# A change to a kernel

A Trainium2 kernel in Tile. Each change is traced through the code before it is run; then its result is given, and at the end why.

## The inputs

The reference program's inputs, by name, type and shape:

~~~text
L0_attn_x: float32 [2, 2048, 256]
L0_attn_qkv_w: float32 [256, 768]
L0_attn_qkv_b: float32 [768]
L0_attn_out_w: float32 [256, 256]
L0_attn_out_b: float32 [256]
L0_ffn_g1: float32 [256]
L0_ffn_be1: float32 [256]
L0_ffn_mix_w: float32 [256, 256]
L0_ffn_mix_b: float32 [256]
L0_ffn_g2: float32 [256]
L0_ffn_be2: float32 [256]
L0_ffn_router_w: float32 [256, 8]
L0_ffn_w1: float32 [8, 256, 1024]
L0_ffn_b1: float32 [8, 1024]
L0_ffn_w2: float32 [8, 1024, 256]
L0_ffn_b2: float32 [8, 256]
~~~

## The kernel

This version passes the check below. Parts that the changes do not touch are left out, as marked.

~~~python
from contextlib import ExitStack
from heapq import heappop, heappush
import concourse.bass as bass
import concourse.tile as tile
from concourse import mybir
from concourse._compat import with_exitstack
from concourse.masks import make_identity
F32 = mybir.dt.float32
F32R = mybir.dt.float32r
I32 = mybir.dt.int32
AF = mybir.ActivationFunctionType
ALU = mybir.AluOpType
AX = mybir.AxisListType
PSUM = bass.MemoryType.PSUM
P = 128
B, S, D = 2, 2048, 256
H, HD = 16, 16
G = 4
F, E = 1024, 8
NTB = B * S // 512
TPB = S // 512
NFC = F // P
EPS = 1e-5
TILE = 256
NEARLY = -(-(2 * (B * S - 512) - E * (TILE - 1)) // TILE)
NWHOLE = -(-(2 * B * S - E * (TILE - 1)) // TILE)
NHALF = (2 * B * S + E * (P - 1)) // P - 2 * NWHOLE
NTILE = NWHOLE + NHALF
NAFTER = 1
ROOM = B * S + TILE
LIST = E * ROOM + (E - 1) * TILE
BIG = 3.0e38
HIGH = -4096
ROW_BV, ROW_OB, ROW_G1, ROW_BE1, ROW_MB = range(5)
COL_BQK, COL_BSW, COL_G2, COL_BE2, COL_B1 = 0, 8, 16, 18, 20
N_COLS = COL_B1 + E * NFC
CST_COS, CST_SIN, CST_ONE, CST_SEL, CST_REV = 0, 8, 16, 24, 28
N_CST = CST_REV + E
# ... lines 39 to 55 left out
):
# ... lines 57 to 60 left out
    cp = ctx.enter_context(tc.tile_pool(name="cp", bufs=1))
    ident = cp.tile([P, P], F32, name="ident")
    make_identity(nc, ident)
    wide_rows = cp.tile([P, 2, D], F32, name="wide_rows")
    rows_sb = cp.tile([P, 5, 2], F32, name="rows_sb")
    cols_sb = cp.tile([P, N_COLS], F32, name="cols_sb")
    cst_sb = cp.tile([P, N_CST], F32, name="cst_sb")
    tri = cp.tile([P, P], F32, name="tri")
    ones = cp.tile([P, P], F32, name="ones")
    order_i = cp.tile([P, NTILE], I32, name="order_i")
    order = cp.tile([P, NTILE], F32, name="order")
    after = cp.tile([P, E, NAFTER], F32, name="after")
    base = cp.tile([P, E], F32, name="base")
    tok = cp.tile([P, NTB * 4], I32, name="tok")
    seen = cp.tile([P, E], F32, name="seen")
    lp = ctx.enter_context(tc.tile_pool(name="lists", bufs=1, space=bass.MemoryType.DRAM))
    x_list = lp.tile([LIST, D + 2], F32, name="x_list")
    acc = lp.tile([B * S + P, D], F32, name="acc")
    accv = acc[0 : B * S].rearrange("(n i p) d -> n p i d", p=P, i=4)
    none = cp.tile([P, D + 2], F32, name="none")
    none_i = cp.tile([P, 1], I32, name="none_i")
    filled: list = []
    placed: list = []
    def wait_for(ins, others):
        for other in others:
            tc.add_manual_dep(
                ins,
                other.name,
                mybir.DependencyInfo(mybir.DependencyClass.Sync, mybir.DependencyReason.DATA),
                reason="rows of the lists",
            )
    def op_mul(eng, out, a, k, op, b):
        if eng is nc.vector:
            eng.scalar_tensor_tensor(out, a, k, b, op, ALU.mult)
        else:
            t = cp.tile(list(a.shape), F32, name="op_mul", tag=f"op_mul{a.shape[1:]}")
            eng.tensor_single_scalar(t, a, k, op)
            eng.tensor_mul(out, t, b)
    def rsqrt(r, v, q, eng):
        nc.vector.tensor_single_scalar(
            q.bitcast(I32), v.bitcast(I32), 1, ALU.logical_shift_right
        )
        nc.vector.tensor_scalar(
            r.bitcast(I32), q.bitcast(I32), -1.0, float(0x5F3759DF), ALU.mult, ALU.add
        )
        nc.vector.tensor_scalar_mul(v, v, -0.5)
        for _ in range(3):
            eng.tensor_mul(q, r, r)
            eng.tensor_mul(q, q, v)
            op_mul(eng, r, q, 1.5, ALU.add, r)
    bp = ctx.enter_context(tc.tile_pool(name="chain", bufs=1))
    ps_mx = ctx.enter_context(tc.tile_pool(name="ps_mx", bufs=3, space=PSUM))
    with ExitStack() as actx:
        ep = actx.enter_context(tc.tile_pool(name="early", bufs=1))
        ap_ = actx.enter_context(tc.tile_pool(name="attn", bufs=1))
        dp = actx.enter_context(tc.tile_pool(name="stacks", bufs=1, space=bass.MemoryType.DRAM))
        ps_sc = actx.enter_context(tc.tile_pool(name="ps_sc", bufs=4, space=PSUM))
        ps_av = actx.enter_context(tc.tile_pool(name="ps_av", bufs=1, space=PSUM))
        wqk = ep.tile([P, 2, 2, H, HD], F32, name="wqk")
        wv = ep.tile([P, 2, H, HD], F32, name="wv")
        ow = bp.tile([P, 2, D], F32, name="ow")
        mixw = bp.tile([P, 2, D], F32, name="mixw")
        rw = bp.tile([P, 2, E], F32, name="rw")
        bqk = ep.tile([P, 2, 2], F32, name="bqk")
        vt: list = []
        def make_values():
            pool = ap_ if vt else ep
            t = pool.tile([P, 16, 17 * H + 16], F32, name=f"vt{len(vt)}")
            nc.gpsimd.memset(t[:, :, 17 * H :], 0.0)
            nc.gpsimd.memset(
                t[:, :, 0 : 17 * H].rearrange("p k (h c) -> p k h c", c=17)[:, :, :, HD:], 1.0
            )
            vt.append(t)
        mt = [ap_.tile([P, 4, P], F32, name=f"mt{i}", tag=f"mt{i}") for i in range(2)]
        sel = [ap_.tile([P, P], F32R, name=f"sel{i}", tag=f"sel{i}") for i in range(2)]
        x_in: dict = {}
        def load_x(b, tb):
            n = b * TPB + tb
            pool, tag, bufs = (ap_, f"km{tb % 2}", 3) if b == 0 else (ep, "x_in", 1)
            x_in[b, tb] = pool.tile([P, 4, D], F32, name=f"x_in_{n}", tag=tag, bufs=bufs)
            return nc.sync.dma_start(out=x_in[b, tb], in_=xv[n]).ins
        ET = mybir.EngineType
        IN_ORDER = {ET.PE, ET.Activation, ET.DVE, ET.SP}
        with tc.tile_pool(name="wraw", bufs=1) as wp, tc.manual_schedule(engines=IN_ORDER):
            wr = bp.tile([P, 2, H, 3, HD], F32, name="wr", tag="zx", bufs=1)
            cs = wp.tile([P, 2, H, 8], F32, name="cs")
            nc.sync.dma_start(out=cst_sb, in_=cst)
            nc.scalar.dma_start(
                out=cs.rearrange("p a h d -> p (a h d)"), in_=rope.partition_broadcast(P)
            )
            load_x(0, 0)
            nc.scalar.dma_start(
                out=wr.rearrange("p c h t d -> p c (h t d)"),
                in_=qkv_w.rearrange("(c p) n -> p c n", p=P),
            )
            nc.sync.dma_start(out=cols_sb, in_=cols)
            def rotate(eng, s):
                ins = []
                for c in range(2):
                    u1, u2 = wr[:, c, :, s, 0:8], wr[:, c, :, s, 8:16]
                    for dst, a, b_, op in (
                        (wqk[:, c, s, :, 0:8], u1, u2, ALU.subtract),
                        (wqk[:, c, s, :, 8:16], u2, u1, ALU.add),
                    ):
                        t1 = wp.tile([P, H, 8], F32, name="t1", tag=f"t1_{s}", bufs=2)
                        t2 = wp.tile([P, H, 8], F32, name="t2", tag=f"t2_{s}", bufs=2)
                        ins.append(eng.tensor_mul(t1, a, cs[:, 0]).ins)
                        eng.tensor_mul(t2, b_, cs[:, 1])
                        eng.tensor_tensor(dst, t1, t2, op)
                return ins
            for i in range(2):
                nc.gpsimd.memset(mt[i], 0.0)
            dense = bp.tile([P, 4, HD], F32, name="dense", tag="comb", bufs=1)
            nc.vector.tensor_copy(dense, ident.rearrange("p (j r) -> p j r", r=32)[:, :, 0:HD])
            dense = dense.rearrange("p j d -> p (j d)")
            rotate(nc.gpsimd, 1)
            make_values()
            nc.gpsimd.memset(none, 0.0)
            nc.gpsimd.iota(none_i, pattern=[[0, 1]], base=B * S, channel_multiplier=1)
# ... lines 180 to 194 left out
            after_i = bp.tile([P, E, NAFTER], I32, name="after_i", tag="after_i", bufs=1)
            nc.gpsimd.iota(after_i, pattern=[[ROOM, E], [P, NAFTER]], base=0, channel_multiplier=1)
            nc.gpsimd.tensor_copy(after, after_i)
            nc.gpsimd.iota(tok, pattern=[[P, NTB * 4]], base=0, channel_multiplier=1)
            nc.gpsimd.memset(seen, 0.0)
            turned_ = rotate(nc.vector, 0)
            for tb in range(1, TPB):
                wait_for(load_x(0, tb), turned_[:1])
            t3 = bp.tile([P, 2, G], F32, name="t3", tag="rest", bufs=1)
            t4 = bp.tile([P, 2, G], F32, name="t4", tag="both", bufs=1)
            for s in range(2):
                nc.vector.tensor_mul(
                    t3[:, s],
                    cols_sb[:, COL_BQK + 4 * s : COL_BQK + 4 * s + 4],
                    cst_sb[:, CST_COS : CST_COS + 4],
                )
                nc.vector.tensor_mul(
                    t4[:, s],
                    cols_sb[:, COL_BSW + 4 * s : COL_BSW + 4 * s + 4],
                    cst_sb[:, CST_SIN : CST_SIN + 4],
                )
            nc.vector.tensor_add(t3, t3, t4)
        def make_sel():
            for p in range(2):
                t5 = ap_.tile([P, 1], F32, name="t5", tag="t5", bufs=2)
                nc.vector.tensor_add(
                    t5, ident[:, 2 * p : 2 * p + 1], ident[:, 2 * p + 1 : 2 * p + 2]
                )
                for at in (64 + 2 * p, 65 + 2 * p):
                    nc.vector.tensor_add(t5, t5, ident[:, at : at + 1])
                nc.vector.tensor_copy(sel[p], t5.to_broadcast([P, P]))
        def dense_bias():
            ps = ps_sc.tile([P, 4], F32, name="ps_bqk", tag="sc")
            for gl in range(2):
                nc.tensor.matmul(
                    ps[64 * gl : 64 * gl + 64, :],
                    lhsT=dense,
                    rhs=t3.rearrange("p s (hh gl) -> p gl (s hh)", gl=2)[:, gl],
                    start=True,
                    stop=True,
                )
            nc.vector.tensor_copy(bqk.rearrange("p s hh -> p (s hh)"), ps)
        visits = [(b, qb, g) for b in range(B) for qb in range(TPB) for g in range(G)]
        NSTEP = len(visits) * 16
        AHEAD = 18
        now = [0]
        todo: list = [[], []]
        count = [0]
        def later(steps, fn, cost=0.0, urgent=False):
            count[0] += 1
            heappush(todo[0 if urgent else 1], (now[0] + steps, count[0], cost, fn))
        def work(budget):
            for heap in todo:
                while heap and heap[0][0] <= now[0] and budget > 0:
                    _, _, cost, fn = heappop(heap)
                    fn()
                    budget -= cost
        held: set = set()
        def holding(name, fn, *args):
            if name in held:
                later(1, lambda: holding(name, fn, *args))
            else:
                held.add(name)
                fn(*args)
        leading = [True]
        def bank(name, *shape):
            if leading[0]:
                return ps_sc.tile([P, *shape], F32, name=name, tag="sc")
            return ps_mx.tile([P, *shape], F32, name=name, tag="mx")
        xT: dict = {}
        stores: list = []
        stack: dict = {}
        km: dict = {}
        qm: dict = {}
        mrow: dict = {}
        def prep_x(b, tb, c):
            if c == 0:
                xT[b, tb] = ep.tile([P, 2, 512], F32, name=f"xT_{b}_{tb}", tag="xT", bufs=4)
            ps = bank("ps_x", 512)
            for i in range(4):
                nc.tensor.transpose(
                    ps[:, i * P : (i + 1) * P], x_in[b, tb][:, i, c * P : (c + 1) * P], ident
                )
            nc.scalar.copy(xT[b, tb][:, c, :], ps)
        def qk_parts(b, tb, s, hh):
            first = leading[0]
            at_once = first and hh == 0 and (s == 1 or tb == 0)
            full, hi = (
                ap_.tile([P, 512], F32, name=k, tag="ex", bufs=8)
                if first and hh == 0 and s == 1
                else ep.tile([P, 512], F32, name=k, tag=k, bufs=2)
                for k in ("full", "hi")
            )
            ps = bank("ps_qk", 512)
            def product(c):
                nc.tensor.matmul(
                    ps,
                    lhsT=wqk[:, c, s, 8 * hh : 8 * hh + 8, :].rearrange("p h d -> p (h d)"),
                    rhs=xT[b, tb][:, c, :],
                    start=(c == 0),
                    stop=(c == 1),
                )
                if c == 1:
                    nc.scalar.activation(full, ps, AF.Identity, bias=bqk[:, s, hh : hh + 1])
            def split():
                nc.vector.tensor_single_scalar(
                    hi.bitcast(I32), full.bitcast(I32), HIGH, ALU.bitwise_and
                )
                lo = full
                (nc.vector if at_once else nc.gpsimd).tensor_sub(lo, full, hi)
                name = f"st_{b}_{tb}_{s}_{hh}"
                t = dp.tile([8, HD, 4, 512], F32, name=name, tag=name)
                stack[b, tb, s, hh] = t
                parts = (hi, lo, hi, lo) if s == 0 else (hi, hi, lo, lo)
                for pair in range(2 if at_once else 0):
                    to = km[0][pair][:, tb * 512 : (tb + 1) * 512] if s else qm[0][pair]
                    to = to.bitcast(F32).rearrange("(h d r) s -> r (h d) s", d=HD, r=4)
                    for r, part in enumerate(parts):
                        (nc.sync, nc.gpsimd)[r % 2].dma_start(
                            out=to[r], in_=part[32 * pair : 32 * pair + 32, :]
                        )
                def store():
                    for r, part in enumerate(parts):
                        (nc.sync if first else nc.gpsimd).dma_start(
                            out=t[:, :, r].rearrange("h d s -> (h d) s"), in_=part
                        )
                if at_once:
                    stores.append(store)
                else:
                    store()
            return lambda: product(0), lambda: product(1), split
        def prep_qk(b, tb, s, hh):
            first, second, split = qk_parts(b, tb, s, hh)
            first()
            second()
            if leading[0]:
                split()
            else:
                later(1, split)
        def prep_v(b, kt, n=2):
            ps = bank("ps_v", n, D)
            for i in range(n):
                k = kt % 4 + i
                for c in range(2):
                    nc.tensor.matmul(
                        ps[:, i, :],
                        lhsT=xT[b, kt // 4][:, c, k * P : (k + 1) * P],
                        rhs=wv[:, c].rearrange("p h d -> p (h d)"),
                        start=(c == 0),
                        stop=(c == 1),
                    )
            nc.scalar.copy(
                vt[b][:, kt : kt + n, 0 : 17 * H].rearrange("p k (h c) -> p k h c", c=17)[
                    :, :, :, 0:HD
                ],
                ps.rearrange("p k (h d) -> p k h d", d=HD),
            )
        def load_stack(dst, b, tb, s, g, pair):
            at = 4 * (g % 2) + 2 * pair
            nc.sync.dma_start(
                out=dst.bitcast(F32),
                in_=stack[b, tb, s, g // 2][at : at + 2].rearrange("h d r s -> (h d r) s"),
            )
        def load_k(w):
            b, _, g = visits[w]
            km[w] = [
                ap_.tile([P, S], F32R, name=f"km_{w}_{pair}", tag=f"km{pair}", bufs=3)
                for pair in range(2)
            ]
            for tb in range(TPB if w else 0):
                for pair in range(2):
                    load_stack(km[w][pair][:, tb * 512 : (tb + 1) * 512], b, tb, 1, g, pair)
        def load_q(w):
            b, qb, g = visits[w]
            qm[w] = []
            for pair in range(2):
                t = ap_.tile([P, 512], F32R, name=f"qm_{w}_{pair}", tag=f"qm{pair}", bufs=3)
                qm[w].append(t)
                if w:
                    load_stack(t, b, qb, 0, g, pair)
        pm: dict = {}
        def maxima(t, half):
            w, kt = divmod(t, 16)
            i = 2 * kt + half
            qt, kb, pair = i // 8, (i // 2) % 4, i % 2
            if w == 0:
                qt, kb = kb, qt
            if i == 0:
                pm[w] = ap_.tile([P, 4, 4, 4], F32, name=f"pm_{w}", tag="pm", bufs=2)
            ps = [ps_mx.tile([P, 512], F32, name="ps_mx", tag="mx") for _ in range(2)]
            for j in range(2):
                r = slice(64 * j, 64 * j + 64)
                nc.tensor.matmul(
                    ps[j],
                    lhsT=qm[w][pair][r, qt * P : (qt + 1) * P],
# ... lines 390 to 399 left out
        def maxima_done(w):
            m = mt[w % 2]
            nm = ap_.tile([P, 4, 4], F32, name="nm", tag="nm", bufs=2)
            nc.vector.tensor_reduce(nm, pm.pop(w), AX.X, ALU.max, negate=True)
            def part(t, low):
                return t.rearrange("p i (j k l) -> p i k j l", j=2, l=2)[:, :, 0:2, :, low]
            nmv = nm.rearrange("p i (k j) -> p i k j", j=2)
# ... lines 407 to 410 left out
            def rows_of():
                ps = bank("ps_m", 512)
                for i in range(4):
                    nc.tensor.transpose(ps[:, i * P : (i + 1) * P], m[:, i, :], ident)
                t = ap_.tile([P, 512], F32R, name=f"mrow_{w}", tag="mrow", bufs=2)
                nc.scalar.copy(t, ps)
                mrow[w] = t
            later(2, rows_of, 0.5, urgent=True)
        def scores(w, kt, pair):
            sc = [ps_sc.tile([P, 512], F32, name="ps_sc", tag="sc") for _ in range(2)]
            for j in range(2):
                r = slice(64 * j, 64 * j + 64)
                nc.tensor.matmul(
                    sc[j],
                    lhsT=km[w][pair][r, kt * P : (kt + 1) * P],
                    rhs=qm[w][pair][r, :],
                    start=True,
                    stop=False,
                )
            for j in range(2):
                r = slice(64 * j, 64 * j + 64)
                nc.tensor.matmul(
                    sc[j], lhsT=sel[pair][r, :], rhs=mrow[w][r, :], start=False, stop=True
                )
            out = []
            for j in range(2):
                ex = ap_.tile([P, 512], F32, name="ex", tag="ex", bufs=8)
                nc.scalar.activation(ex, sc[j], AF.Exp, scale=0.25)
                out.append(ex)
            return out
        av_of: dict = {}
        otok: dict = {}
        def values(w, kt, exs):
            b, _, g = visits[w]
            if kt == 0:
                av_of[w] = ps_av.tile([P, 512], F32, name=f"av_{w}", tag="av")
            av = av_of[w]
            for h in range(4):
                at = 17 * (4 * g + h)
                nc.tensor.matmul(
                    av[32 * h : 32 * h + 32, :],
                    lhsT=vt[b][:, kt, at : at + 32],
                    rhs=exs[h],
                    start=(kt == 0),
                    stop=(kt == 15),
                )
            if kt == 15:
                attn_out(w)
        def attn_out(w):
            b, qb, g = visits[w]
            av = av_of.pop(w)
            avs = bp.tile([P, 512], F32, name="avs", tag="avs", bufs=2)
            nc.scalar.copy(avs, av)
            if g == 0:
                otok[b, qb] = bp.tile([P, 4, D], F32, name=f"otok_{b}_{qb}", tag="otok", bufs=1)
            def divide():
# ... lines 467 to 470 left out
                rd = bp.tile([P, 4, 4], F32, name="rd", tag="rd", bufs=2)
# ... lines 472 to 484 left out
            later(1, divide, 0.5, urgent=True)
        def turned(src, dst, c, scale, bias, name):
            ps = bank(name, 512)
            for i in range(4):
                nc.tensor.transpose(ps[:, i * P : (i + 1) * P], src(i, c), ident)
            if scale is None:
                nc.scalar.activation(dst[:, c, :], ps, AF.Identity, bias=bias(c))
            else:
                nc.scalar.activation(dst[:, c, :], ps, AF.Identity, bias=bias(c), scale=scale(c))
        def small(name, *shape):
            return bp.tile([P, *shape], F32, name=name, tag=name, bufs=1)
        def two_products(name, turned_in, w, k, sum_, mv):
# ... lines 497 to 508 left out
            def moments(i):
                st = bp.tile([P, 6], F32, name="st", tag="st", bufs=3)
                nc.vector.bn_stats(st, sum_[:, i, :])
                nc.vector.bn_aggr(mv[:, i, :], st)
# ... lines 513 to 515 left out
        def residual(b, qb):
            n = b * TPB + qb
            xres[n] = bp.tile([P, 4, D], F32, name=f"xr_{n}", tag="xr", bufs=2)
            nc.sync.dma_start(out=xres[n], in_=xv[n])
            nc.gpsimd.tensor_add(
                xres[n], xres[n], wide_rows[:, 0:1, :].to_broadcast([P, 4, D])
            )
        def block(b, qb):
# ... lines 524 to 527 left out
            oT = bp.tile([P, 2, 512], F32, name=f"oT_{n}", tag="fT", bufs=1)
# ... lines 529 to 542 left out
            def project(k):
                two_products("ps_p", oT, ow, k, xr, mv)
                if k == 1:
                    later(3, lambda: norms(n, xr, mv, eng, pitch, gap))
            for k in range(2):
                later(3 + 2 * pitch * k, lambda k=k: project(k), 2.0)
        def norms(n, xr, mv, eng, pitch, gap):
            z = bp.tile([P, 4, D], F32, name=f"z_{n}", tag="zx", bufs=1)
            x2 = bp.tile([P, 4, D], F32, name=f"x2_{n}", tag="x2", bufs=1)
            nT = bp.tile([P, 2, 512], F32, name=f"nT_{n}", tag="fT", bufs=1)
            mv2 = small("mv2", 4, 2)
            def normalize():
# ... lines 555 to 563 left out
                def scaled(i):
                    nc.scalar.activation(
                        z[:, i, :],
                        xr[:, i, :],
                        AF.Identity,
                        bias=nb[:, i : i + 1],
                        scale=r2[:, i : i + 1],
                    )
                def rest():
                    for i in range(4):
                        first(i)
                    nc.gpsimd.tensor_add(x2, xr, wide_rows[:, 1:2, :].to_broadcast([P, 4, D]))
                def first(i):
                    eng.tensor_scalar(
                        xr[:, i, :],
                        xr[:, i, :],
                        mv[:, i, 0:1],
                        r1[:, i : i + 1],
                        ALU.subtract,
                        ALU.mult,
                    )
# ... lines 585 to 602 left out
            def mix(k):
                two_products("ps_mix", nT, mixw, k, x2, mv2)
                if k == 1:
                    later(3, lambda: lists(n, xr, x2, mv2, eng, gap))
            normalize()
        def lists(n, xr, x2, mv, eng, gap):
            zx = bp.tile([P, 2, 4, D + 2], F32, name=f"zx_{n}", tag="zx", bufs=1)
            n2T = bp.tile([P, 2, 512], F32, name=f"n2T_{n}", tag="fT", bufs=1)
# ... lines 611 to 615 left out
                def scaled(i):
                    nc.scalar.activation(
                        zx[:, 0, i, 0:D],
                        x2[:, i, :],
                        AF.Identity,
                        bias=nb[:, i : i + 1],
                        scale=r[:, i : i + 1],
                    )
                def rest():
                    nc.gpsimd.tensor_add(xr, xr, x2)
                    nc.gpsimd.tensor_copy(zx[:, 0, :, D].bitcast(I32), tok[:, 4 * n : 4 * n + 4])
                    nc.gpsimd.tensor_copy(zx[:, 1, :, 0 : D + 1], zx[:, 0, :, 0 : D + 1])
# ... lines 628 to 664 left out
            def done():
                queue = nc.gpsimd if n == NTB - 1 else nc.sync
                queue.dma_start(out=accv[n], in_=xr)
                held.discard("chain")
            make_rows()
        def choose(lg, comb, n, zx, eng, then):
            NH = 4
            rev = cst_sb[:, CST_REV : CST_REV + E].unsqueeze(1).to_broadcast([P, NH, E])
            def wide(t):
                return t.unsqueeze(2).to_broadcast([P, NH, E])
            def first_max(src, one, tag):
                m, k = small(f"m{tag}", NH), small(f"k{tag}", NH)
                nc.vector.tensor_reduce(m, src, AX.X, ALU.max)
                nc.vector.tensor_tensor(one, src, wide(m), ALU.is_equal)
                nc.vector.tensor_mul(one, one, rev)
                nc.vector.tensor_reduce(k, one, AX.X, ALU.max)
                nc.vector.tensor_tensor(one, one, wide(k), ALU.is_equal)
                return m
            def over_experts(dst, src):
                if eng is nc.vector:
                    nc.vector.tensor_reduce(dst, src, AX.X, ALU.add)
                    return
                half = small("half", NH, E // 2)
                eng.tensor_add(half, src[:, :, 0:4], src[:, :, 4:8])
                eng.tensor_add(half[:, :, 0:2], half[:, :, 0:2], half[:, :, 2:4])
                eng.tensor_add(dst, half[:, :, 0], half[:, :, 1])
            one = [small(f"one{k}", NH, E) for k in range(2)]
            rest, both = small("rest", NH, E), small("both", NH, E)
            top = first_max(lg, one[0], "1")
            def second():
                nc.vector.scalar_tensor_tensor(rest, one[0], -BIG, lg, ALU.mult, ALU.add)
                first_max(rest, one[1], "2")
                eng.tensor_add(both, one[0], one[1])
                nc.vector.tensor_sub(rest, lg, wide(top))
                nc.scalar.activation(rest, rest, AF.Exp)
                later(1 if eng is nc.vector else 2, places, 0.3)
            def places():
# ... lines 702 to 723 left out
                at_i = bp.tile([P, 2, NH], I32, name="at_i", tag="at_i", bufs=2)
# ... lines 725 to 749 left out
        def fill_after():
            at = bp.tile([P, E, NAFTER], F32, name="places_after", tag="after", bufs=1)
            at_i = bp.tile([P, E, NAFTER], I32, name="after_i", tag="after_i", bufs=1)
            nc.gpsimd.tensor_add(at, after, seen.unsqueeze(2).to_broadcast([P, E, NAFTER]))
            nc.gpsimd.tensor_copy(at_i, at)
            def fill(e):
                for k in range(NAFTER):
                    ins = nc.gpsimd.indirect_dma_start(
                        out=x_list,
                        out_offset=bass.IndirectOffsetOnAxis(ap=at_i[:, e, k : k + 1], axis=0),
                        in_=none,
                        in_offset=None,
                    ).ins
                    tc.declare_no_dep(ins, group="lists", reason="after the rows of all tokens")
                    tc.add_to_no_dep_group("lists", ins)
                    wait_for(ins, recent[-1:])
                    filled.append(ins)
            for e in range(E):
# ... lines 768 to 770 left out
        taken = cp.tile([1, E + 1], F32, name="taken")
        def tile_list(n, size, short, last_list):
# ... lines 773 to 775 left out
            work_ = bp.tile([1, 1024], F32, name="tiles", tag="fT", bufs=1)
            def row(*shape):
                k, at = 1, room[0]
                for d in shape:
                    k *= d
                room[0] += k
                t = work_[:, at : at + k]
                return t if len(shape) == 1 else t.rearrange("p (a b) -> p a b", b=shape[1])
# ... lines 784 to 813 left out
            nc.vector.tensor_scalar(
                d, tiles, -1.0, float(ROOM // size), ALU.mult, ALU.add
            )
            which, start = row(n), row(n)
            if others:
                nc.vector.tensor_add(d, d, taken[:, 1:])
                nc.vector.tensor_sub(d, d, taken[:, 0:E])
            nc.vector.tensor_reduce(which, past, AX.X, ALU.add)
            nc.vector.tensor_mul(past, past, d.unsqueeze(1).to_broadcast([1, n, E]))
            nc.vector.tensor_reduce(start, past, AX.X, ALU.add)
            nc.vector.tensor_add(start, start, order[0:1, 0:n])
            if others:
                nc.vector.tensor_scalar_add(start, start, taken[:, 0:1])
            nc.vector.tensor_scalar_min(which, which, float(E - 1))
            k = len(lists_of)
            which_i = cp.tile([1, n], I32, name=f"which_{k}")
            start_i = cp.tile([1, n], I32, name=f"start_{k}")
            nc.vector.tensor_copy(which_i, which)
            nc.vector.tensor_copy(start_i, start)
            lists_of.append((which_i, start_i))
            if not last_list:
                nc.vector.tensor_sub(cnt, tiles, last)
                nc.vector.tensor_scalar(cnt, cnt, float(n), 0.0, ALU.add, ALU.max)
                nc.vector.tensor_tensor(cnt, cnt, tiles, ALU.min)
                if not others:
                    nc.vector.memset(taken, 0.0)
                nc.vector.tensor_add(taken[:, 0:E], taken[:, 0:E], cnt)
        def early_tiles():
            tile_list(NEARLY, TILE, TILE - 1, False)
        def other_tiles():
            tile_list(NWHOLE - NEARLY, TILE, TILE - 1, False)
            nc.vector.tensor_scalar_mul(taken, taken, float(TILE // P))
            tile_list(NHALF, P, 0, True)
        def no_tokens():
            ins = nc.sync.dma_start(
                out=x_list[E * ROOM :].rearrange("(a p) w -> p a w", p=P),
                in_=none.unsqueeze(1).to_broadcast([P, (LIST - E * ROOM) // P, D + 2]),
            )
            filled.append(ins.ins)
        def load_rest():
            for j, k in enumerate((ROW_OB, ROW_MB)):
                nc.sync.dma_start(
                    out=wide_rows[:, j, :], in_=rows[k * D : (k + 1) * D].partition_broadcast(P)
                )
            with nc.allow_non_contiguous_dma(reason="small vectors to columns"):
                nc.sync.dma_start(out=rows_sb, in_=rows_col)
            nc.sync.dma_start(out=ow, in_=out_w.rearrange("(c p) n -> p c n", p=P))
            nc.sync.dma_start(out=mixw, in_=mix_w.rearrange("(c p) n -> p c n", p=P))
            nc.sync.dma_start(out=rw, in_=router_w.rearrange("(c p) e -> p c e", p=P))
            for c in range(2):
                at = slice(c * P, (c + 1) * P)
                nc.gpsimd.tensor_add(mixw[:, c, at], mixw[:, c, at], ident)
        def small_steps(at, items):
            for fn, cost, *args in items:
                later(at, lambda fn=fn, args=args: fn(*args), cost)
                at += 2 if cost > 1 else 1
        def qk_items(b, tb, which):
            return [(prep_qk, 2.0, b, tb, s, hh) for s, hh in which]
        def v_items(b, tb):
            return [(prep_v, 2.0, b, kt) for kt in range(4 * tb, 4 * tb + 4, 2)]
        make_values()
        with tc.manual_schedule(engines=IN_ORDER):
            load_q(0)
            load_k(0)
            for tb in range(TPB - 1):
                for c in range(2):
                    prep_x(0, tb, c)
                if tb == 0:
                    first, second, split = qk_parts(0, 0, 0, 0)
                    first()
                    dense_bias()
                    second()
                    split()
                prep_qk(0, tb, 1, 0)
                if tb == 0:
                    for c in range(2):
                        nc.scalar.copy(wv[:, c], wr[:, c, :, 2, :])
            make_sel()
            late_q = [(TPB - 2, 1), (TPB - 1, 0), (TPB - 1, 1)]
            pieces: list = [("x", TPB - 1, c) for c in range(2)] + [("qk", TPB - 1, 1, 0)]
            more = [("qk", tb, 1, 1) for tb in range(TPB)]
            more += [("qk", tb, 0, hh) for tb in range(TPB) for hh in range(2) if (tb, hh) not in late_q][1:]
            for kt in range(16):
                if kt % 2 == 0:
                    pieces.append(more.pop(0))
                pieces.append(("v", kt))
            assert not more
            soon: list = []
            def piece():
                for item in list(soon):
                    item[0] -= 1
                    if item[0] <= 0:
                        soon.remove(item)
                        item[1]()
                if not pieces:
                    return
                item = pieces[0]
                if item[0] == "qk":
                    _, *which = pieces.pop(0)
                    first, second, split = qk_parts(0, *which)
                    pieces.insert(0, ("fn", second, split))
                    first()
                elif item[0] == "fn":
                    _, second, split = pieces.pop(0)
                    second()
                    soon.append([2, split])
                elif item[0] == "x":
                    prep_x(0, *pieces.pop(0)[1:])
                else:
                    prep_v(0, pieces.pop(0)[1], 1)
            now[0] = 0
            for k, (tb, hh) in enumerate(late_q):
                small_steps(12 + 2 * k, qk_items(0, tb, ((0, hh),)))
            for tb, at in enumerate((38, 52, 104, 168)):
                later(at - 6, lambda tb=tb: load_x(1, tb))
                small_steps(at, [(prep_x, 0.5, 1, tb, c) for c in range(2)])
                small_steps(
                    at + 3,
                    qk_items(1, tb, ((1, 0), (1, 1), (0, 0), (0, 1))) + v_items(1, tb),
                )
            for w in range(2, len(visits)):
                later(16 * w - AHEAD - 10, lambda w=w: load_k(w))
                later(16 * w - AHEAD - 6, lambda w=w: load_q(w))
            later(8, load_rest)
            later(36, lambda: nc.sync.dma_start(out=acc[B * S :], in_=none[:, 0:D]))
            later(37, no_tokens)
            def max_step(t, half):
                if t < NSTEP:
                    maxima(t, half)
            for t in range(AHEAD):
                now[0] = t - AHEAD
                if t == 8:
                    load_q(1)
                    load_k(1)
                elif 2 <= t < 7:
                    stores.pop(0)()
                for half in range(2):
                    max_step(t, half)
                    piece()
                work(1.0)
            assert not pieces and not soon and not stores
            leading[0] = False
            before = None
            for t in range(NSTEP):
                now[0] = t
                w, kt = divmod(t, 16)
                exs = scores(w, kt, 0) + scores(w, kt, 1)
                max_step(t + AHEAD, 0)
                work(1.0)
                if before is not None:
                    values(*before)
                max_step(t + AHEAD, 1)
                before = (w, kt, exs)
            values(*before)
            now[0] = NSTEP
    wtp = ctx.enter_context(tc.tile_pool(name="weights", bufs=1))
    kp = ctx.enter_context(tc.tile_pool(name="ffn", bufs=1))
    ps_h = ctx.enter_context(tc.tile_pool(name="ps_h", bufs=2, space=PSUM))
    ps_y = ctx.enter_context(tc.tile_pool(name="ps_y", bufs=2, space=PSUM))
    ps_t = ctx.enter_context(tc.tile_pool(name="ps_t", bufs=1, space=PSUM))
    x_tiles = [x_list.rearrange("(t s p) w -> t p s w", p=P, s=k) for k in (1, 2)]
    w1v = w1.rearrange("e (c p) f -> e p c f", p=P)
    w2v = w2.rearrange("e (k p) d -> e p k d", p=P)
    b1v = cols[:, COL_B1:].rearrange("p (e k) -> e p k", e=E)
    first_tile = (0, NEARLY, NWHOLE)
    def load_tile(t):
        k = sum(t >= first for first in first_tile) - 1
        which_i, start_i = lists_of[k]
        i = t - first_tile[k]
        ns = 1 if t >= NWHOLE else TILE // P
        e = nc.sync.value_load(which_i[0:1, i : i + 1], min_val=0, max_val=E - 1)
        at = nc.sync.value_load(
            start_i[0:1, i : i + 1], min_val=0, max_val=LIST // (ns * P) - 1
        )
        pool, bufs = (wtp, 2) if t < 2 else (kp, 4)
        b1 = kp.tile([P, NFC], F32, name=f"b1_{t}", tag="b1", bufs=5) if t >= 2 else wtp.tile(
            [P, NFC], F32, name=f"b1_{t}", tag="b1", bufs=2
        )
        w1t = pool.tile([P, 2, F], F32, name=f"w1_{t}", tag="w1", bufs=bufs)
        w2t = pool.tile([P, NFC, D], F32, name=f"w2_{t}", tag="w2", bufs=bufs)
        xg = wtp.tile([P, ns, D + 2], F32, name=f"xg_{t}", tag="xg", bufs=6)
        ins = nc.sync.dma_start(
            out=xg, in_=x_tiles[ns - 1][bass.ds(at, 1)].rearrange("a p s w -> (a p) s w")
        ).ins
        if t == NEARLY:
            assert len(filled) > E * NAFTER
        if t in (0, NEARLY):
            wait_for(ins, filled + placed)
        elif t < NEARLY:
            tc.declare_no_dep(ins, group="lists", reason="rows of full tiles of earlier blocks")
            tc.add_to_no_dep_group("lists", ins)
        nc.sync.dma_start(out=b1, in_=b1v[bass.ds(e, 1)].rearrange("a p k -> (a p) k"))
        nc.sync.dma_start(out=w1t, in_=w1v[bass.ds(e, 1)].rearrange("a p c f -> (a p) c f"))
        nc.sync.dma_start(out=w2t, in_=w2v[bass.ds(e, 1)].rearrange("a p k d -> (a p) k d"))
        def load_b2():
            b2t = kp.tile([P, D], F32, name=f"b2_{t}", tag="b2", bufs=6)
            nc.sync.dma_start(out=b2t, in_=b2[bass.ds(e, 1)].to_broadcast([P, D]))
            return b2t
        return xg, b1, w1t, w2t, load_b2 if t < 2 else load_b2()
    def turn_tile(t, xg):
        ns = xg.shape[1]
        xT = wtp.tile([P, 2, ns * P], F32, name=f"xT_{t}", tag="xgT", bufs=2)
        ps = ps_t.tile([P, 2, ns * P], F32, name="ps_x", tag="t")
        for c in range(2):
            for s in range(ns):
                nc.tensor.transpose(
                    ps[:, c, s * P : (s + 1) * P], xg[:, s, c * P : (c + 1) * P], ident
                )
        for c in range(2):
            nc.vector.tensor_scalar(
                xT[:, c, :],
                ps[:, c, :],
                cols_sb[:, COL_G2 + c : COL_G2 + c + 1],
                cols_sb[:, COL_BE2 + c : COL_BE2 + c + 1],
                ALU.mult,
# ... lines 1029 to 1031 left out
    def between():
        now[0] += 1
        work(1.0)
    def hidden(t, xT, b1, w1t):
        n = xT.shape[2]
        hT = kp.tile([P, NFC, n], F32, name=f"hT_{t}", tag="hT", bufs=2)
        for k in range(NFC):
            ps = ps_h.tile([P, n], F32, name="ps_h", tag="h")
# ... lines 1040 to 1050 left out
    def add_tile(t, xg, w2t, b2t, hT):
        for s in range(xg.shape[1]):
            ps = ps_y.tile([P, D], F32, name="ps_y", tag="y")
# ... lines 1054 to 1063 left out
            y = kp.tile([P, D], F32, name=f"y_{t}_{s}", tag="y", bufs=4)
# ... lines 1065 to 1075 left out
    with tc.manual_schedule(engines=IN_ORDER):
        DEPTH = 4
# ... lines 1078 to 1081 left out
        before = None
# ... lines 1083 to 1094 left out
    to = out.rearrange("(n p i) d -> n p i d", p=P, i=4)
    os_ = []
    for n in range(NTB):
        o = (
            kp.tile([P, 4, D], F32, name=f"o_{n}", tag="o", bufs=NTB - 2)
            if n >= 2
            else wtp.tile([P, 2, F], F32, name=f"o_{n}", tag="w1", bufs=2)[:, 0, :].rearrange(
# ... lines 1102 to 1106 left out
    for n, o in enumerate(os_):
        eng = nc.gpsimd if n % 2 == 0 else nc.vector
        mv = kp.tile([P, 4, 2], F32, name="mv", tag="mvz", bufs=4)
        for i in range(4):
            st = kp.tile([P, 6], F32, name="st", tag="stz", bufs=4)
            nc.vector.bn_stats(st, o[:, i, :])
            nc.vector.bn_aggr(mv[:, i, :], st)
        v, r, q, nb = (
            kp.tile([P, 4], F32, name=k, tag=k, bufs=4) for k in ("vz", "rz", "qz", "nbz")
# ... lines 1116 to 1128 left out
def _heads(vec):
    import numpy as np
    t = np.zeros((4, 32, G), vec.dtype)
    t[:, :HD, :] = vec.reshape(G, 4, HD).transpose(1, 2, 0)
    return t.reshape(P, G)
def kernel(**inputs):
# ... lines 1135 to 1149 left out
    cols = np.zeros((P, N_COLS), f32)
# ... lines 1151 to 1159 left out
    cos, sin = np.cos(freqs).astype(f32), np.sin(freqs).astype(f32)
    cst = np.zeros((P, N_CST), f32)
# ... lines 1162 to 1184 left out
    for name, v in given.items():
        v = np.ascontiguousarray(v)
        arrays[f"in_{name}"] = v
        args.append(
            nc.dram_tensor(f"in_{name}", v.shape, mybir.dt.from_np(v.dtype), kind="ExternalInput").ap()
        )
    args.append(nc.dram_tensor("out_0", (B * S, D), F32, kind="ExternalOutput").ap())
# ... lines 1192 to 1196 left out
~~~

## The check

Each version is built for the chip and then run in the instruction-level simulator with its race detector on. The run must end, and the outputs must be finite and agree with the reference within bounds. A version can fail by a data race, a semaphore race, a deadlock, NaN or inf, wrong values, a read of memory that it has not written, or a refusal by the build. The simulator fills memory that was never written with NaN and refuses most reads of bytes that still belong to an earlier tile. Tile gives a tile its slot at its first write; tiles of one tag take their slots in the order in which the code first writes them, while other ready work may be reordered; a deadlock over slots is found when the kernel is built. The race detector takes semaphore waits and drains, with what follows from them, as order. Queue order serves between TensorE's matmuls and transposes, except in the row-tile case below; on another engine it does not order a compute instruction's write after an earlier compute instruction's read, whatever the distance. It also counts as data races, when nothing orders them, two engines on one PSUM bank and 32-partition quadrant, reads included; two matmuls from different row tiles of one tiling mode into one bank and quadrant; and two Pool instructions in which different Q7 cores both read or both write the same 16 partitions, the cores being counted from each operand's start partition. A wait on an engine's compute instruction covers its earlier compute instructions. Most reads of SBUF or PSUM bytes last written under another tensor's name are refused, padding included.

## Change 1, to the kernel above

~~~diff
--- before.py
+++ after.py
@@ -139,41 +139,49 @@
             pool, tag, bufs = (ap_, f"km{tb % 2}", 3) if b == 0 else (ep, "x_in", 1)
             x_in[b, tb] = pool.tile([P, 4, D], F32, name=f"x_in_{n}", tag=tag, bufs=bufs)
             return nc.sync.dma_start(out=x_in[b, tb], in_=xv[n]).ins
+        def make_sel():
+            for p in range(2):
+                t5 = ap_.tile([P, 1], F32, name="t5", tag="t5", bufs=2)
+                nc.vector.tensor_add(
+                    t5, ident[:, 2 * p : 2 * p + 1], ident[:, 2 * p + 1 : 2 * p + 2]
+                )
+                for at in (64 + 2 * p, 65 + 2 * p):
+                    nc.vector.tensor_add(t5, t5, ident[:, at : at + 1])
+                nc.vector.tensor_copy(sel[p], t5.to_broadcast([P, P]))
         ET = mybir.EngineType
         IN_ORDER = {ET.PE, ET.Activation, ET.DVE, ET.SP}
         with tc.tile_pool(name="wraw", bufs=1) as wp, tc.manual_schedule(engines=IN_ORDER):
             wr = bp.tile([P, 2, H, 3, HD], F32, name="wr", tag="zx", bufs=1)
             cs = wp.tile([P, 2, H, 8], F32, name="cs")
-            nc.sync.dma_start(out=cst_sb, in_=cst)
-            nc.scalar.dma_start(
+            nc.sync.dma_start(
                 out=cs.rearrange("p a h d -> p (a h d)"), in_=rope.partition_broadcast(P)
             )
-            load_x(0, 0)
             nc.scalar.dma_start(
                 out=wr.rearrange("p c h t d -> p c (h t d)"),
                 in_=qkv_w.rearrange("(c p) n -> p c n", p=P),
             )
-            nc.sync.dma_start(out=cols_sb, in_=cols)
-            def rotate(eng, s):
-                ins = []
-                for c in range(2):
-                    u1, u2 = wr[:, c, :, s, 0:8], wr[:, c, :, s, 8:16]
-                    for dst, a, b_, op in (
-                        (wqk[:, c, s, :, 0:8], u1, u2, ALU.subtract),
-                        (wqk[:, c, s, :, 8:16], u2, u1, ALU.add),
-                    ):
-                        t1 = wp.tile([P, H, 8], F32, name="t1", tag=f"t1_{s}", bufs=2)
-                        t2 = wp.tile([P, H, 8], F32, name="t2", tag=f"t2_{s}", bufs=2)
-                        ins.append(eng.tensor_mul(t1, a, cs[:, 0]).ins)
-                        eng.tensor_mul(t2, b_, cs[:, 1])
-                        eng.tensor_tensor(dst, t1, t2, op)
-                return ins
+            load_x(0, 0)
+            nc.scalar.dma_start(out=cols_sb, in_=cols)
+            nc.sync.dma_start(out=cst_sb, in_=cst)
+            make_sel()
+            def rotate(s):
+                u1, u2 = wr[:, :, :, s, 0:8], wr[:, :, :, s, 8:16]
+                cos, sin = (cs[:, k].unsqueeze(1).to_broadcast([P, 2, H, 8]) for k in range(2))
+                t = [
+                    wp.tile([P, 2, H, 8], F32, name=f"t{k}", tag=f"t{k}", bufs=1) for k in range(4)
+                ]
+                first_ = nc.vector.tensor_mul(t[0], u1, cos).ins
+                nc.vector.tensor_mul(t[1], u2, sin)
+                nc.vector.tensor_mul(t[2], u2, cos)
+                nc.vector.tensor_mul(t[3], u1, sin)
+                nc.vector.tensor_sub(wqk[:, s, :, :, 0:8], t[0], t[1])
+                nc.vector.tensor_add(wqk[:, s, :, :, 8:16], t[2], t[3])
+                return first_
             for i in range(2):
                 nc.gpsimd.memset(mt[i], 0.0)
             dense = bp.tile([P, 4, HD], F32, name="dense", tag="comb", bufs=1)
             nc.vector.tensor_copy(dense, ident.rearrange("p (j r) -> p j r", r=32)[:, :, 0:HD])
             dense = dense.rearrange("p j d -> p (j d)")
-            rotate(nc.gpsimd, 1)
             make_values()
             nc.gpsimd.memset(none, 0.0)
             nc.gpsimd.iota(none_i, pattern=[[0, 1]], base=B * S, channel_multiplier=1)
@@ -197,9 +205,9 @@
             nc.gpsimd.tensor_copy(after, after_i)
             nc.gpsimd.iota(tok, pattern=[[P, NTB * 4]], base=0, channel_multiplier=1)
             nc.gpsimd.memset(seen, 0.0)
-            turned_ = rotate(nc.vector, 0)
+            turned_ = rotate(0)
             for tb in range(1, TPB):
-                wait_for(load_x(0, tb), turned_[:1])
+                wait_for(load_x(0, tb), [turned_])
             t3 = bp.tile([P, 2, G], F32, name="t3", tag="rest", bufs=1)
             t4 = bp.tile([P, 2, G], F32, name="t4", tag="both", bufs=1)
             for s in range(2):
@@ -214,15 +222,7 @@
                     cst_sb[:, CST_SIN : CST_SIN + 4],
                 )
             nc.vector.tensor_add(t3, t3, t4)
-        def make_sel():
-            for p in range(2):
-                t5 = ap_.tile([P, 1], F32, name="t5", tag="t5", bufs=2)
-                nc.vector.tensor_add(
-                    t5, ident[:, 2 * p : 2 * p + 1], ident[:, 2 * p + 1 : 2 * p + 2]
-                )
-                for at in (64 + 2 * p, 65 + 2 * p):
-                    nc.vector.tensor_add(t5, t5, ident[:, at : at + 1])
-                nc.vector.tensor_copy(sel[p], t5.to_broadcast([P, P]))
+            rotate(1)
         def dense_bias():
             ps = ps_sc.tile([P, 4], F32, name="ps_bqk", tag="sc")
             for gl in range(2):
@@ -263,6 +263,7 @@
             return ps_mx.tile([P, *shape], F32, name=name, tag="mx")
         xT: dict = {}
         stores: list = []
+        doubles: list = []
         stack: dict = {}
         km: dict = {}
         qm: dict = {}
@@ -281,19 +282,21 @@
             at_once = first and hh == 0 and (s == 1 or tb == 0)
             full, hi = (
                 ap_.tile([P, 512], F32, name=k, tag="ex", bufs=8)
-                if first and hh == 0 and s == 1
+                if first and s == 1
                 else ep.tile([P, 512], F32, name=k, tag=k, bufs=2)
                 for k in ("full", "hi")
             )
             ps = bank("ps_qk", 512)
-            def product(c):
+            def product(c, then=None):
                 nc.tensor.matmul(
                     ps,
-                    lhsT=wqk[:, c, s, 8 * hh : 8 * hh + 8, :].rearrange("p h d -> p (h d)"),
+                    lhsT=wqk[:, s, c, 8 * hh : 8 * hh + 8, :].rearrange("p h d -> p (h d)"),
                     rhs=xT[b, tb][:, c, :],
                     start=(c == 0),
                     stop=(c == 1),
                 )
+                if then is not None:
+                    then()
                 if c == 1:
                     nc.scalar.activation(full, ps, AF.Identity, bias=bqk[:, s, hh : hh + 1])
             def split():
@@ -313,16 +316,26 @@
                         (nc.sync, nc.gpsimd)[r % 2].dma_start(
                             out=to[r], in_=part[32 * pair : 32 * pair + 32, :]
                         )
-                def store():
-                    for r, part in enumerate(parts):
+                def store(which=range(4)):
+                    for r in which:
                         (nc.sync if first else nc.gpsimd).dma_start(
-                            out=t[:, :, r].rearrange("h d s -> (h d) s"), in_=part
+                            out=t[:, :, r].rearrange("h d s -> (h d) s"), in_=parts[r]
                         )
+                def double():
+                    v = (
+                        t.rearrange("h d (a b) s -> (h d) a b s", b=2)
+                        if s
+                        else t.rearrange("h d (b a) s -> (h d) a b s", b=2)
+                    )
+                    nc.sync.dma_start(out=v[:, :, 1], in_=v[:, :, 0])
                 if at_once:
                     stores.append(store)
+                elif first:
+                    store((0, 2) if s else (0, 1))
+                    doubles.append(double)
                 else:
                     store()
-            return lambda: product(0), lambda: product(1), split
+            return lambda: product(0), lambda then=None: product(1, then), split
         def prep_qk(b, tb, s, hh):
             first, second, split = qk_parts(b, tb, s, hh)
             first()
@@ -873,32 +886,48 @@
             return [(prep_v, 2.0, b, kt) for kt in range(4 * tb, 4 * tb + 4, 2)]
         make_values()
         with tc.manual_schedule(engines=IN_ORDER):
+            def idle(n):
+                ps = bank("ps_none", 512)
+                for _ in range(n):
+                    nc.tensor.matmul(
+                        ps,
+                        lhsT=mt[0][:, 0, :],
+                        rhs=mt[0].rearrange("p i q -> p (i q)"),
+                        start=True,
+                        stop=True,
+                    )
+            idle(6)
             load_q(0)
             load_k(0)
+            soon: list = []
             for tb in range(TPB - 1):
                 for c in range(2):
                     prep_x(0, tb, c)
                 if tb == 0:
+                    idle(1)
                     first, second, split = qk_parts(0, 0, 0, 0)
                     first()
-                    dense_bias()
-                    second()
+                    second(dense_bias)
                     split()
-                prep_qk(0, tb, 1, 0)
+                first, second, split = qk_parts(0, tb, 1, 0)
+                first()
+                second()
+                if tb < TPB - 2:
+                    split()
+                else:
+                    soon.append([1, split])
                 if tb == 0:
                     for c in range(2):
                         nc.scalar.copy(wv[:, c], wr[:, c, :, 2, :])
-            make_sel()
             late_q = [(TPB - 2, 1), (TPB - 1, 0), (TPB - 1, 1)]
             pieces: list = [("x", TPB - 1, c) for c in range(2)] + [("qk", TPB - 1, 1, 0)]
             more = [("qk", tb, 1, 1) for tb in range(TPB)]
             more += [("qk", tb, 0, hh) for tb in range(TPB) for hh in range(2) if (tb, hh) not in late_q][1:]
             for kt in range(16):
+                pieces.append(("v", kt))
                 if kt % 2 == 0:
                     pieces.append(more.pop(0))
-                pieces.append(("v", kt))
             assert not more
-            soon: list = []
             def piece():
                 for item in list(soon):
                     item[0] -= 1
@@ -946,12 +975,16 @@
                     load_q(1)
                     load_k(1)
                 elif 2 <= t < 7:
-                    stores.pop(0)()
+                    stores.pop(1 if t < 6 else 0)()
                 for half in range(2):
                     max_step(t, half)
                     piece()
                 work(1.0)
-            assert not pieces and not soon and not stores
+            assert not pieces and not stores
+            for _, split in soon:
+                split()
+            for k, double in enumerate(doubles):
+                later(k // 2, double)
             leading[0] = False
             before = None
             for t in range(NSTEP):
@@ -959,9 +992,9 @@
                 w, kt = divmod(t, 16)
                 exs = scores(w, kt, 0) + scores(w, kt, 1)
                 max_step(t + AHEAD, 0)
-                work(1.0)
                 if before is not None:
                     values(*before)
+                work(1.0)
                 max_step(t + AHEAD, 1)
                 before = (w, kt, exs)
             values(*before)
~~~

### Trace

1. Hunks in order.
 - `make_sel` moves up, into the first manual schedule: tags `t5`, `sel0`, `sel1`.
 - The startup DMAs change queue and order (`cs`, `x_in`, `cst_sb` on SP; `wr`, `cols_sb` on ACT).
 - `rotate` becomes DVE only, with tags `t0`..`t3`, bufs 1; `wqk` is now indexed `[s, c]`. `rotate(1)` runs last.
 - `wait_for` gets `[turned_]`.
 - `qk_parts`: `ex` slots for every leading s == 1, `product(c, then)`, `store(which)`, and `double` (DRAM to DRAM on SP).
 - `idle` matmuls into tag `sc`.
 - The third `split` is deferred through `soon`; v and qk pieces swap.
 - `stores.pop(1 if t < 6 else 0)`; leftover `soon` and `doubles` are flushed; `work` moves after `values`.

2. `make_sel` reads `ident`, `sel` and `ap_`, all defined above it. DVE runs it after the Pool work of `make_identity`, which Tile makes it wait for. `t5` has 2 slots for two trips, and `sel[p]` is first read in `scores`. Every byte has a writer before its reader.

3. Is the new `rotate` correct in shape? `wr[:, :, :, s, 0:8]` is [128,2,16,8]. `cs[:, k]` is [128,16,8], unsqueezed and broadcast to [128,2,16,8]. That is three free dimensions, which the three 3-D patterns that the Trainium skill gives for `s3s3d3_tt` can hold. The output `wqk[:, s, :, :, 0:8]` has the same shape, its second axis being c. Values: t0−t1 = u1·cos − u2·sin, and t2+t3 = u2·cos + u1·sin, as before. The only printed reader uses `wqk[:, s, c, ...]`, and both axes have size 2. Both SBUF inputs start at partition 0.

4. Could the single-slot temporaries block? `rotate(1)` writes t0 after `rotate(0)`'s subtract has read it, earlier in the DVE list, so its slot release lies behind. Bytes: four times 1024, against four tags times two times 512 before; both are 4096. `wr` (tag `zx`) keeps its data until the later `nc.scalar.copy(wv...)`, so `rotate(1)` reads live bytes.

5. Startup cycle? SP: cs, x_in_0, cst_sb, then load_x(0,1..3) waiting on DVE's first multiply. That multiply needs `cs` (SP, earlier) and `wr` (ACT queue). DVE before it needs only `ident`. The t3 products need `cols_sb` and `cst_sb`, issued earlier. There is no loop.

6. `idle`: operands are `mt[0][:, 0, :]` [128,128] and [128,512] F32, and the whole tile is covered by `nc.gpsimd.memset(mt[i], 0.0)`. The output is one 2 KiB bank. `sc` first writes: idle(6) slot 0, ps_x slots 1 and 2, idle(1) slot 3, ps_qk slot 0, ps_bqk slot 1. Slot 0's only accessors are earlier PE matmuls; slot 1's last is the ACT copy of `xT`. Nobody reads `ps_none`, and later tiles of the slot start with `start=True` or a transpose, so stale data is overwritten. The later write to `mt[0]` in `maxima_done` is partly left out; Tile tracks it against these reads.

7. `second(dense_bias)`: the c=1 matmul closes its group, then `dense_bias` writes ps_bqk in its own bank and DVE copies it to `bqk`, then the activation reads `bqk`. The writer is traced before the reader. DVE has `rotate(1)` before that copy, which needs nothing from PE.

8. Count the pieces: 2 x + 2 for the first qk + 16 v + 8·2 = 36, equal to 2·AHEAD. Index 0 splits (tb2,s1,h0), then x. Index 2/3 is qk(3,1,0), index 4 v0, index 5 its split and qk(0,1,1) first; index 6 second, 7 v1, 8 v2 with the split. For kt=14: v14 at 32, first at 33, second at 34, v15 at 35. The last split has counter 1 left, so it stays in `soon`, and the new loop runs it. `assert not pieces and not stores` holds if step 9 holds.

9. Stores: before t=0 the list is A(q0), B(k0), C(k1); D(k2) is added at t=0. At t=2 pop(1)=B, then E(k3) is appended in that t. t=3 C, t=4 D, t=5 E, t=6 pop(0)=A. Five pops, five stores, and every index is valid. load_q(1)/load_k(1) at t=8 read g=1, `stack[..][4:6]` and `stack[..][6:8]`, hh=0, all stored by t=6.

10. Can tag `ex` deadlock now that it serves hh=1? B, C, D and E fill 8 slots. qk(0,1,1) writes `full` at t=3 and needs B's release; B's last accessors are the SP stores at t=2. qk(1,1,1) at t=5 needs C (t=3). qk(2,1,1) at t=7 needs D (t=4). qk(3,1,1) at t=9 needs E (t=5). Each release precedes its waiter, and those SP stores wait only on earlier DVE work. At main t=0 `scores` takes four slots whose users end in SP stores at the splits, since `double` touches only DRAM. In the ep tags, A's slot is free after t=6, and the first other s=0 piece is later (index 21, t=10).

11. Early reads of `km[0]`? For w=0 the swap makes kb = i//8: kb 0 for t 0..3, kb 2 from t=8, kb 3 from t=12. The deferred kb 2 split is traced at t=0, kb 3 at t=2. Both precede their readers.

12. `double`: s=1 has parts (hi,hi,lo,lo) and stores r=0,2. With r=2a+b, v[:,:,1] is r=1,3, copied from r=0,2. s=0 has (hi,lo,hi,lo), stores r=0,1; with r=2b+a, v[:,:,1] is 2,3 from 0,1. Both reproduce the former contents. Source and destination share no element. The Trainium skill says two DMAs of one queue are not ordered, so waits are required. Both name the same DRAM tile `t`, and the stores, double and `load_stack` reads are all tracked accesses of it in trace order.

13. Is any stack read before its double? Eight doubles are queued when now = −1, due −1,−1,0,0,1,1,2,2. load_k(2), the first hh=1 reader, is due at 4 in the same non-urgent heap, and load_q(2) at 8. The heap pops by due time, so even an exhausted budget keeps doubles first. `stack[0,1,0,0]` and `stack[0,2,0,0]` are needed only from w=4 and w=8. The late_q items have `first` False and store all four parts.

14. `work` after `values`: `attn_out` queues `divide` for t+1, so it does not run in the same call. `avs` is copied by ACT inside `attn_out`, before the next `av` is written. rows_of is due at 16w−1, still before `scores` at 16w. Load_k(w) at 16w−28 still precedes maxima at 16w−18. The printed `mx` banks opened by a callback also finish within it. Bodies of `divide` and `two_products` are partly left out, and nothing is assumed of them.

15. Weighing: no fault was followed to a failure. The riskiest new access is the DRAM copy `out=v[:, :, 1], in_=v[:, :, 0]`; it is closed by the shared tile `t` and by `later(k // 2, double)` falling due before `load_k(2)`. Next is `ex` reuse, closed by the pop order. The forecast is that the version will pass.

Verdict before the run: it passes the check (chance of passing: 85 in 100).

### Result

The version passed the check. It also gave the right result on a Trainium2 chip.

## Why change 1 passed

A near version read memory that it had not written, or went out of bounds:

~~~text
RuntimeError: Attempt to read data for sbuf tensor bqk_106 (id: 26) accessed memory that's uninitialized
~~~

From that version to this one:

~~~diff
--- before.py
+++ after.py
@@ -288,5 +288,5 @@
             )
             ps = bank("ps_qk", 512)
-            def product(c):
+            def product(c, then=None):
                 nc.tensor.matmul(
                     ps,
@@ -296,4 +296,6 @@
                     stop=(c == 1),
                 )
+                if then is not None:
+                    then()
                 if c == 1:
                     nc.scalar.activation(full, ps, AF.Identity, bias=bqk[:, s, hh : hh + 1])
@@ -334,5 +336,5 @@
                 else:
                     store()
-            return lambda: product(0), lambda: product(1), split
+            return lambda: product(0), lambda then=None: product(1, then), split
         def prep_qk(b, tb, s, hh):
             first, second, split = qk_parts(b, tb, s, hh)
@@ -906,6 +908,5 @@
                     first, second, split = qk_parts(0, 0, 0, 0)
                     first()
-                    second()
-                    dense_bias()
+                    second(dense_bias)
                     split()
                 first, second, split = qk_parts(0, tb, 1, 0)
~~~

`bqk` has one writer, the `nc.vector.tensor_copy` in `dense_bias`, and its first reader is the activation in `product(1)` with `bias=bqk[:, s, hh : hh + 1]`. The change must therefore trace `dense_bias` before that activation. The kernel before the change called it between `first()` and `second()`; this version places it between the second matmul and the activation with `second(dense_bias)`. In `product`, `then()` stands after the matmul and before `if c == 1`. The lambda `then=None: product(1, then)` carries it there.

The near version called `second()` and then `dense_bias()`. The activation was traced with no earlier write of `bqk`, so no dependency could bind it to a writer. The message names exactly that tensor: "sbuf tensor bqk_106 ... accessed memory that's uninitialized". The deciding rules come from the code and the message: Tile derives a dependency from accesses already traced, and the simulator refuses an activation's read of `bias` bytes that were never written.

The other new risks hold in the code. `ps_bqk` takes its own `sc` slot beside the still unread `ps_qk`. The four pops of index 1 free `ex` slots before each new s = 1, hh = 1 piece writes them; the last pop, of index 0, frees the `full` and `hi` slots of the q store. The eight doubles fall due by 2, before `load_k(2)` at 4.

The trace in hindsight. The forecast was right. Step 7 decided it: it sets the `bqk` copy before the activation, which is the place where the near version failed. Recounted and confirmed: 36 pieces, five pops for five stores, eight doubles due from -1 to 2, and 4096 bytes of temporaries before and after. Step 5 ("DVE before it needs only `ident`") passes over the omitted lines 180 to 194, and step 2 takes the engine of `make_identity` unprinted. Step 14 partly rests on the omitted `maxima_done` call. The pass settles the pattern-shape doubt of step 3 and shows that those omitted lines do no harm in this version.

To carry over. When a change moves the helper that writes a small operand such as a bias around a split matmul and its evacuation, check that the write is traced before the first instruction that reads the operand, following the callback into the closure.
